# Separate completion semaphores for the four late second-projection weight slabs in a hand-synchronised post-LN transformer layer

A Trainium2 kernel in raw Bass for eight cores, reviewed for correctness before it was run.

## The reference

~~~python
import numpy as np
import jax
import jax.numpy as jnp
def _softmax(x, axis=-1):
    return jax.nn.softmax(x, axis=axis)
def _gelu(x):
    return jax.nn.gelu(x, approximate=True)
def _silu(x):
    return jax.nn.silu(x)
def _sigmoid(x):
    return jax.nn.sigmoid(x)
def _layernorm(x, axis=-1, eps=1e-5):
    m = jnp.mean(x, axis=axis, keepdims=True)
    v = jnp.var(x, axis=axis, keepdims=True)
    return (x - m) / jnp.sqrt(v + eps)
def _scatter_add(tgt, idx, src, axis=0):
    return tgt.at[idx].add(src)
def _segment_sum(src, seg, n):
    return jax.ops.segment_sum(src, seg, n)
kernel_name = 'mk_seq_postln_d1_jaxref_2048_a02b2d'
def setup_inputs(seed: int = 0):
    np.random.seed(seed)
    _w = jnp.asarray
    def _L0_attn_setup():
        import jax, jax.numpy as jnp
        import numpy as np
        B, S, D, H = (4, 2048, 2048, 16)
        DH = D // H
        key = jax.random.key(seed)
        ks = jax.random.split(key, 11)
        p = 0.02
        return {'x': jax.random.normal(ks[0], (B, S, D), jnp.float32), 'Wq': jax.random.normal(ks[1], (D, D), jnp.float32) * p, 'bq': jax.random.normal(ks[2], (D,), jnp.float32) * p, 'Wk': jax.random.normal(ks[3], (D, D), jnp.float32) * p, 'bk': jax.random.normal(ks[4], (D,), jnp.float32) * p, 'Wv': jax.random.normal(ks[5], (D, D), jnp.float32) * p, 'bv': jax.random.normal(ks[6], (D,), jnp.float32) * p, 'Wo': jax.random.normal(ks[7], (D, D), jnp.float32) * p, 'bo': jax.random.normal(ks[8], (D,), jnp.float32) * p, 'spiral_weight': jax.random.normal(ks[9], (H,), jnp.float32), 'helix_rotation': jax.random.normal(ks[10], (D,), jnp.float32)}
    _L0_attn_in = _L0_attn_setup()
    def _L0_ffn_setup():
        import jax, jax.numpy as jnp
        import numpy as np
        L, N, E, H, K = (2048, 8, 2048, 8192, 8)
        key = jax.random.key(seed)
        ks = jax.random.split(key, 6)
        return {'x': jax.random.normal(ks[0], (L, N, E), dtype=jnp.float32), 'proj1': jax.random.normal(ks[1], (H, E), dtype=jnp.float32) * 0.02, 'proj1_bias': jax.random.normal(ks[2], (H,), dtype=jnp.float32) * 0.02, 'proj2': jax.random.normal(ks[3], (E, H), dtype=jnp.float32) * 0.02, 'proj2_bias': jax.random.normal(ks[4], (E,), dtype=jnp.float32) * 0.02, 'gate_w': jax.random.normal(ks[5], (E, K), dtype=jnp.float32)}
    _L0_ffn_in = _L0_ffn_setup()
    _d = {
        "L0_attn_x": _L0_attn_in["x"],
        "L0_attn_Wq": _L0_attn_in["Wq"],
        "L0_attn_bq": _L0_attn_in["bq"],
        "L0_attn_Wk": _L0_attn_in["Wk"],
        "L0_attn_bk": _L0_attn_in["bk"],
        "L0_attn_Wv": _L0_attn_in["Wv"],
        "L0_attn_bv": _L0_attn_in["bv"],
        "L0_attn_Wo": _L0_attn_in["Wo"],
        "L0_attn_bo": _L0_attn_in["bo"],
        "L0_attn_spiral_weight": _L0_attn_in["spiral_weight"],
        "L0_attn_helix_rotation": _L0_attn_in["helix_rotation"],
        "L0_ffn_proj1": _L0_ffn_in["proj1"],
        "L0_ffn_proj1_bias": _L0_ffn_in["proj1_bias"],
        "L0_ffn_proj2": _L0_ffn_in["proj2"],
        "L0_ffn_proj2_bias": _L0_ffn_in["proj2_bias"],
        "L0_ffn_gate_w": _L0_ffn_in["gate_w"],
    }
    _x0 = _d["L0_attn_x"]
    _d["L0_attn_x"] = jax.random.normal(jax.random.fold_in(jax.random.key(seed), 1), (4, 2048, 2048), dtype=_x0.dtype)
    del _x0
    return _d
def reference(L0_attn_x, L0_attn_Wq, L0_attn_bq, L0_attn_Wk, L0_attn_bk, L0_attn_Wv, L0_attn_bv, L0_attn_Wo, L0_attn_bo, L0_attn_spiral_weight, L0_attn_helix_rotation, L0_ffn_proj1, L0_ffn_proj1_bias, L0_ffn_proj2, L0_ffn_proj2_bias, L0_ffn_gate_w):
    def _L0_attn_ref(x, Wq, bq, Wk, bk, Wv, bv, Wo, bo, spiral_weight, helix_rotation):
        import jax, jax.numpy as jnp
        import numpy as np
        B, S, D, H = (4, 2048, 2048, 16)
        DH = D // H
        b, s, d = x.shape
        h, dh = (H, d // H)
        q = (x @ Wq.T + bq).reshape(b, s, h, dh)
        k = (x @ Wk.T + bk).reshape(b, s, h, dh)
        v = (x @ Wv.T + bv).reshape(b, s, h, dh)
        rot = helix_rotation.reshape(h, dh)
        q = q * jnp.cos(rot)
        k = k * jnp.sin(rot)
        scores = jnp.einsum('bshd,bthd->bhst', q, k) / np.sqrt(dh).astype(np.float32)
        scores = scores * spiral_weight[None, :, None, None]
        attn = jax.nn.softmax(scores, axis=-1)
        out = jnp.einsum('bhst,bthd->bshd', attn, v).reshape(b, s, d)
        return out @ Wo.T + bo
    def _L0_ffn_ref(x, proj1, proj1_bias, proj2, proj2_bias, gate_w):
        import jax, jax.numpy as jnp
        import numpy as np
        L, N, E, H, K = (2048, 8, 2048, 8192, 8)
        dst = jnp.argmax(jnp.einsum('lne,ek->lnk', x, gate_w), axis=-1)
        h = jax.nn.gelu(jnp.einsum('lne,he->lnh', x, proj1) + proj1_bias, approximate=False)
        out = jnp.einsum('lnh,eh->lne', h, proj2) + proj2_bias
        del dst
        return out
    x = L0_attn_x
    x = _layernorm(x + _L0_attn_ref(x, L0_attn_Wq, L0_attn_bq, L0_attn_Wk, L0_attn_bk, L0_attn_Wv, L0_attn_bv, L0_attn_Wo, L0_attn_bo, L0_attn_spiral_weight, L0_attn_helix_rotation), axis=-1)
    x = _layernorm(x + _L0_ffn_ref(x, L0_ffn_proj1, L0_ffn_proj1_bias, L0_ffn_proj2, L0_ffn_proj2_bias, L0_ffn_gate_w), axis=-1)
    return x
~~~

## The kernel before

This version failed with a semaphore race:

~~~text
SemaphoreRace: Pool (I-789) increments semaphore 121:s_w4 from 448 to 464 and is not ordered after PE (I-10520)'s wait for it >= 448, which can be met by Pool (I-777) (incremented it to 448) and also by this update: on hardware the wait may pass after either.
~~~

~~~python
import contextlib
import math
import numpy as np
import ml_dtypes
import concourse.bass as bass
import concourse.mybir as mybir
from concourse.bass_utils import run_bass_kernel_spmd
F32 = mybir.dt.float32
BF16 = mybir.dt.bfloat16
AF = mybir.ActivationFunctionType
ALU = mybir.AluOpType
AX = mybir.AxisListType
BF = ml_dtypes.bfloat16
PI = math.pi
RSQRT_DH = 1.0 / math.sqrt(128.0)
EPS = 1e-5
NRING = 6
G_Q, G_K, G_V, G_P1, G_P2 = 0, 16, 32, 48, 112
def ring(g):
    return g % NRING
def ring_full(g):
    return 16 * (g // NRING + 1)
WO_DONE = [(1, 2, 3, 4)] * 2 + [(3, 4, 1, 2)] + [(1, 2, 3, 4)] * 5
TR_BANK = [4, 6, 0, 4, 0, 4, 0, 4]
def build():
    nc = bass.Bass("TRN2", target_bir_lowering=False)
    xt = nc.dram_tensor("xt", [2048, 2048], F32, kind="ExternalInput").ap()
    xn = nc.dram_tensor("xn", [1024, 2048], F32, kind="ExternalInput").ap()
    wqt = nc.dram_tensor("wqt", [16, 128, 2048], F32, kind="ExternalInput").ap()
    wkt = nc.dram_tensor("wkt", [16, 128, 2048], F32, kind="ExternalInput").ap()
    wvt = nc.dram_tensor("wvt", [16, 128, 2048], F32, kind="ExternalInput").ap()
    won = nc.dram_tensor("won", [16, 128, 2048], F32, kind="ExternalInput").ap()
    p1t = nc.dram_tensor("p1t", [64, 128, 2048], F32, kind="ExternalInput").ap()
    p2n = nc.dram_tensor("p2n", [4, 16, 128, 2048], F32, kind="ExternalInput").ap()
    bq2 = nc.dram_tensor("bq2", [128, 16], F32, kind="ExternalInput").ap()
    bk2 = nc.dram_tensor("bk2", [128, 16], F32, kind="ExternalInput").ap()
    bv2 = nc.dram_tensor("bv2", [128, 16], F32, kind="ExternalInput").ap()
    bor = nc.dram_tensor("bor", [1, 2048], F32, kind="ExternalInput").ap()
    b2r = nc.dram_tensor("b2r", [1, 2048], F32, kind="ExternalInput").ap()
    b1b = nc.dram_tensor("b1b", [128, 64], F32, kind="ExternalInput").ap()
    helix2 = nc.dram_tensor("helix2", [128, 16], F32, kind="ExternalInput").ap()
    spiralr = nc.dram_tensor("spiralr", [1, 16], F32, kind="ExternalInput").ap()
    ones_sq = nc.dram_tensor("ones_sq", [128, 128], BF16, kind="ExternalInput").ap()
    ident = nc.dram_tensor("ident", [128, 128], BF16, kind="ExternalInput").ap()
    ones1f = nc.dram_tensor("ones1f", [1, 128], F32, kind="ExternalInput").ap()
    k_scr = nc.dram_tensor("k_scr", [2048, 2048], BF16, kind="Internal").ap()
    v_scr = nc.dram_tensor("v_scr", [16, 2048, 128], BF16, kind="Internal").ap()
    xbo_scr = nc.dram_tensor("xbo_scr", [1024, 2048], F32, kind="Internal").ap()
    x1_scr = nc.dram_tensor("x1_scr", [1024, 2048], F32, kind="Internal").ap()
    r2_scr = nc.dram_tensor("r2_scr", [1024, 512], F32, kind="Internal").ap()
    out = nc.dram_tensor("out", [1024, 2048], F32, kind="ExternalOutput").ap()
    with contextlib.ExitStack() as ctx:
        def sbuf(name, shape, dt, **kw):
            return ctx.enter_context(nc.sbuf_tensor(name, shape, dt, **kw))
        def sem(name):
            return ctx.enter_context(nc.semaphore(name))
        H = sbuf("H", [128, 65536], BF16, is_transpose_dest=True)
        X = sbuf("X", [128, 16384], BF16)
        wslab = [sbuf(f"wslab_{i}", [128, 2048], BF16) for i in range(NRING)]
        b2_bc = sbuf("b2_bc", [128, 2048], F32)
        bo_bc = sbuf("bo_bc", [128, 2048], F32)
        ident_sb = sbuf("ident_sb", [128, 128], BF16)
        ln_st = [sbuf(f"ln_st{i}", [128, 24], F32) for i in range(8)]
        ln_mv = [sbuf(f"ln_mv{i}", [128, 2], F32) for i in range(8)]
        ln_sd = [sbuf(f"ln_sd{i}", [128, 1], F32) for i in range(8)]
        ln_rs = [sbuf(f"ln_rs{i}", [128, 1], F32) for i in range(8)]
        ln_nm = [sbuf(f"ln_nm{i}", [128, 1], F32) for i in range(8)]
        eps_sb = sbuf("eps_sb", [128, 1], F32)
        pool16 = [H[:, i * 2048:(i + 1) * 2048] for i in range(16)]
        pool_q = [H[:, 32768 + i * 1024:32768 + (i + 1) * 1024] for i in range(16)]
        pool_a = [H[:, 49152 + i * 1024:49152 + (i + 1) * 1024] for i in range(16)]
        stage = [X[:, i * 2048:(i + 1) * 2048] for i in range(2)]
        stage2 = [X[:, 4096 + i * 2048:4096 + (i + 1) * 2048] for i in range(2)]
        pt_sb = [X[:, 8192 + i * 1024:8192 + (i + 1) * 1024] for i in range(2)]
        tmp_f = X[:, 10240:12288].bitcast(F32)
        wo_sb = ([H[:, 32768 + i * 2048:32768 + (i + 1) * 2048] for i in range(7)]
                 + [pool16[i] for i in range(9)])
        xb = [H[:, 18432:22528].bitcast(F32), H[:, 22528:26624].bitcast(F32), bo_bc[:]]
        xbo = X[:, 12288:16384].bitcast(F32)
        x1bf = [H[:, 26624 + i * 2048:26624 + (i + 1) * 2048] for i in range(2)]
        hid = [H[:, i * 1024:(i + 1) * 1024] for i in range(64)]
        x1ld = [bo_bc[:, i * 512:(i + 1) * 512] for i in range(4)]
        r2a = [X[:, 8192 + i * 1024:9216 + i * 1024].bitcast(F32) for i in range(8)]
        p2_late = [H[:, 16384 + i * 2048:16384 + (i + 1) * 2048] for i in range(4)]
        r2 = [[H[:, i * 1024:(i + 1) * 1024].bitcast(F32) for i in range(8)],
              [X[:, i * 1024:(i + 1) * 1024].bitcast(F32) for i in range(8)],
              [X[:, 8192 + i * 1024:9216 + i * 1024].bitcast(F32) for i in range(8)],
              [H[:, 8192 + i * 1024:9216 + i * 1024].bitcast(F32) for i in range(8)]]
        helix_sb = sbuf("helix_sb", [128, 16], F32)
        t_a = sbuf("t_a", [128, 16], F32)
        t_b = sbuf("t_b", [128, 16], F32)
        w_sb = sbuf("w_sb", [128, 16], F32)
        cw_sb = sbuf("cw_sb", [128, 16], F32)
        sinv = sbuf("sinv", [128, 16], F32)
        cosv = sbuf("cosv", [128, 16], F32)
        qsc = sbuf("qsc", [128, 16], F32)
        bqs = sbuf("bqs", [128, 16], F32)
        bks = sbuf("bks", [128, 16], F32)
        bq2_sb = sbuf("bq2_sb", [128, 16], F32)
        bk2_sb = sbuf("bk2_sb", [128, 16], F32)
        bv2_sb = sbuf("bv2_sb", [128, 16], F32)
        b1_sb = sbuf("b1_sb", [128, 64], F32)
        spiral_bc = sbuf("spiral_bc", [128, 16], F32)
        spiralr_sb = sbuf("spiralr_sb", [1, 16], F32)
        ones_sq_sb = sbuf("ones_sq_sb", [128, 128], BF16)
        ones1f_sb = sbuf("ones1f_sb", [1, 128], F32)
        qkn = sbuf("qkn", [1, 128], F32)
        negB = sbuf("negB", [128, 1], F32)
        ps = ctx.enter_context(nc.psum_tensor("ps", [128, 4096], F32))
        psA, psB2, psC = ps[:, 0:2048], ps[:, 2048:3072], ps[:, 3072:4096]
        bank = [ps[:, i * 512:(i + 1) * 512] for i in range(8)]
        denraw = stage2[0].bitcast(F32)
        avraw = stage2[1].bitcast(F32)
        s_bias = sem("s_bias")
        s_xt = [sem(f"s_xt{i}") for i in range(16)]
        s_w = [sem(f"s_w{i}") for i in range(NRING)]
        s_kst = [sem("s_kst0"), sem("s_kst1")]
        s_vst = [sem("s_vst0"), sem("s_vst1")]
        s_vt = [sem(f"s_vt{i}") for i in range(16)]
        s_kh = [sem("s_kh0"), sem("s_kh1")]
        s_wo = [sem(f"s_wo{i}") for i in range(16)]
        s_xn, s_xbo = sem("s_xn"), sem("s_xbo")
        s_xb = [sem(f"s_xb{i}") for i in range(3)]
        s_x1w = [sem(f"s_x1w{i}") for i in range(3)]
        s_x1r = [sem(f"s_x1r{i}") for i in range(4)]
        s_r2w = sem("s_r2w")
        s_r2r = sem("s_r2r")
        s_out = sem("s_out")
        pe_spiral, pe_q, pe_qn = sem("pe_spiral"), sem("pe_q"), sem("pe_qn")
        pe_k, pe_kn, pe_negb = sem("pe_k"), sem("pe_kn"), sem("pe_negb")
        pe_v, pe_sc, pe_av = sem("pe_v"), sem("pe_sc"), sem("pe_av")
        pe_wo, pe_wod, pe_tr = sem("pe_wo"), sem("pe_wod"), sem("pe_tr")
        pe_f1, pe_p2, pe_f2 = sem("pe_f1"), sem("pe_p2"), sem("pe_f2")
        a_trig, a_q, a_qsq = sem("a_trig"), sem("a_q"), sem("a_qsq")
        a_k, a_ksq, a_bnd = sem("a_k"), sem("a_ksq"), sem("a_bnd")
        a_negb, a_v, a_exp = sem("a_negb"), sem("a_v"), sem("a_exp")
        a_den, a_sd1, a_x1 = sem("a_den"), sem("a_sd1"), sem("a_x1")
        a_xt, a_gelu, a_sd2 = sem("a_xt"), sem("a_gelu"), sem("a_sd2")
        a_out = sem("a_out")
        d_trig, d_const, d_qn = sem("d_trig"), sem("d_const"), sem("d_qn")
        d_kn, d_bmax, d_bneg = sem("d_kn"), sem("d_bmax"), sem("d_bneg")
        d_av, d_norm, d_r1 = sem("d_av"), sem("d_norm"), sem("d_r1")
        d_mv1, d_nm1, d_x1bf = sem("d_mv1"), sem("d_nm1"), sem("d_x1bf")
        d_r2, d_mv2, d_nm2 = sem("d_r2"), sem("d_mv2"), sem("d_nm2")
        d_out = sem("d_out")
        g_bo, g_out = sem("g_bo"), sem("g_out")
        def pt_buf(h, tc):
            if h == 0:
                return [pt_sb[0], pt_sb[1], pool_a[14], pool_a[15]][tc % 4]
            return pt_sb[tc % 2]
        def half(i, n=1024):
            return slice(i * n, (i + 1) * n)
        block = ctx.enter_context(nc.Block())
        @block.sync
        def _(e):
            for dst, src in ((helix_sb, helix2), (bq2_sb, bq2), (bk2_sb, bk2),
                             (bv2_sb, bv2), (b1_sb, b1b), (spiralr_sb, spiralr),
                             (ones_sq_sb, ones_sq), (ones1f_sb, ones1f),
                             (ident_sb, ident)):
                e.dma_start(out=dst[:], in_=src[:]).then_inc(s_bias, 16)
            e.dma_start(out=b2_bc[:], in_=b2r.to_broadcast([128, 2048])).then_inc(s_bias, 16)
            e.dma_start(out=bo_bc[:], in_=bor.to_broadcast([128, 2048])).then_inc(s_bias, 16)
            for j in range(16):
                e.wait_ge(a_k, 2 * j + 2)
                e.dma_start(out=k_scr[j * 128:(j + 1) * 128, :],
                            in_=stage[j % 2][:]).then_inc(s_kst[j % 2], 16)
            e.wait_ge(s_kst[0], 16)
            e.wait_ge(a_ksq, 32)
            e.dma_start(out=stage2[1][:], in_=k_scr[0:128, :]).then_inc(s_kh[0], 16)
            for j in range(16):
                e.wait_ge(a_v, 2 * j + 2)
                e.dma_start(
                    out=v_scr[:, j * 128:(j + 1) * 128, :].rearrange("tc p c -> p tc c"),
                    in_=stage[j % 2][:].rearrange("p (tc c) -> p tc c", c=128),
                ).then_inc(s_vst[j % 2], 16)
            e.wait_ge(s_vst[0], 128)
            e.wait_ge(s_vst[1], 128)
            e.wait_ge(s_kst[1], 128)
            e.wait_ge(pe_v, 32)
            for tc in range(16):
                e.dma_start_transpose(pool16[tc][:], v_scr[tc]).then_inc(s_vt[tc], 16)
                if tc == 1:
                    e.dma_start(out=stage[1][:], in_=k_scr[128:256, :]).then_inc(s_kh[1], 16)
            for nh in range(2, 16):
                e.wait_ge(pe_sc, 16 * (nh - 1))
                if nh == 2:
                    e.wait_ge(s_kst[0], 128)
                e.dma_start(out=stage[nh % 2][:],
                            in_=k_scr[nh * 128:(nh + 1) * 128, :]).then_inc(s_kh[nh % 2], 16)
            e.wait_ge(s_xbo, 128)
            e.wait_ge(g_bo, 8)
            e.dma_start(out=xb[2], in_=xbo_scr[256:384, :]).then_inc(s_xb[2], 16)
            e.wait_ge(pe_av, 256)
            for s in range(2):
                e.dma_start(out=xb[s], in_=xbo_scr[s * 128:(s + 1) * 128, :]).then_inc(s_xb[s], 16)
            for s in range(8):
                e.wait_ge(a_x1, s + 1)
                e.dma_start(out=x1_scr[s * 128:(s + 1) * 128, :],
                            in_=xb[s % 3]).then_inc(s_x1w[s % 3], 16)
                if s + 3 < 8:
                    e.wait_ge(s_x1w[s % 3], 16 * (s // 3 + 1))
                    e.dma_start(out=xb[s % 3],
                                in_=xbo_scr[(s + 3) * 128:(s + 4) * 128, :],
                                ).then_inc(s_xb[s % 3], 16)
            e.wait_ge(s_x1w[0], 48)
            e.wait_ge(s_x1w[1], 48)
            e.wait_ge(s_x1w[2], 32)
            def x1_load(n):
                p, s = divmod(n, 8)
                e.dma_start(out=x1ld[n % 4],
                            in_=x1_scr[s * 128:(s + 1) * 128, half(p, 512)],
                            ).then_inc(s_x1r[n % 4], 16)
            for n in range(4):
                x1_load(n)
            for n in range(24):
                e.wait_ge(d_r2, n + 1)
                x1_load(n + 4)
                if n < 8:
                    e.dma_start(out=r2_scr[n * 128:(n + 1) * 128, :],
                                in_=r2a[n]).then_inc(s_r2w, 16)
            e.wait_ge(s_r2w, 128)
            e.wait_ge(pe_p2, 50)
            for s in range(8):
                e.dma_start(out=r2[0][s], in_=r2_scr[s * 128:(s + 1) * 128, :],
                            ).then_inc(s_r2r, 16)
            for s in range(8):
                rows = slice(s * 128, (s + 1) * 128)
                if s < 4:
                    e.wait_ge(d_r2, 25 + s)
                    x1_load(28 + s)
                e.wait_ge(d_out, s + 1)
                e.dma_start(out=out[rows, 1536:2048], in_=r2[3][s]).then_inc(s_out, 16)
                e.wait_ge(a_out, 2 * s + 1)
                e.dma_start(out=out[rows, 0:512], in_=r2[0][s]).then_inc(s_out, 16)
                e.wait_ge(g_out, s + 1)
                e.dma_start(out=out[rows, 1024:1536], in_=r2[2][s]).then_inc(s_out, 16)
                e.wait_ge(a_out, 2 * s + 2)
                e.dma_start(out=out[rows, 512:1024], in_=r2[1][s]).then_inc(s_out, 16)
            e.wait_ge(s_out, 512)
        @block.gpsimd
        def _(e):
            def slab(g, src):
                e.dma_start(out=wslab[ring(g)][:], in_=src,
                            max_dma_last_dim=8192).then_inc(s_w[ring(g)], 16)
            for i in range(16):
                e.dma_start(out=pool16[i][:], in_=xt[i * 128:(i + 1) * 128, :],
                            max_dma_last_dim=8192).then_inc(s_xt[i], 16)
            for j in range(16):
                if j >= 6:
                    e.wait_ge(pe_q, j - 5)
                slab(G_Q + j, wqt[j])
            for j in range(16):
                if j < 6:
                    e.wait_ge(pe_q, 11 + j)
                else:
                    e.wait_ge(pe_k, 2 * (j - 5))
                slab(G_K + j, wkt[j])
                if j < 8:
                    rows = slice(j * 128, (j + 1) * 128)
                    if j == 0:
                        e.wait_ge(s_bias, 176)
                    else:
                        e.wait_ge(s_xbo, 16 * j)
                    e.dma_start(out=xbo, in_=xn[rows, :]).then_inc(s_xn, 16)
                    e.wait_ge(s_xn, 16 * (j + 1))
                    e.tensor_add(xbo, xbo, bo_bc[:]).then_inc(g_bo, 1)
                    e.wait_ge(g_bo, j + 1)
                    e.dma_start(out=xbo_scr[rows, :], in_=xbo).then_inc(s_xbo, 16)
            for j in range(16):
                if j < 6:
                    e.wait_ge(pe_k, 2 * (11 + j))
                else:
                    e.wait_ge(pe_v, 2 * (j - 5))
                slab(G_V + j, wvt[j])
            for d in range(16):
                if d < 7:
                    e.wait_ge(pe_sc, 32 * (d + 1))
                else:
                    e.wait_ge(pe_av, 240 + d - 6)
                e.dma_start(out=wo_sb[d], in_=won[d], max_dma_last_dim=8192).then_inc(s_wo[d], 16)
            for n in range(6):
                e.wait_ge(pe_v, 2 * (11 + n))
                slab(G_P1 + n, p1t[n])
            for n in range(6, 64):
                e.wait_ge(pe_f1, n - 5)
                slab(G_P1 + n, p1t[n])
            for n in range(60):
                if n < 6:
                    e.wait_ge(pe_f1, 59 + n)
                else:
                    e.wait_ge(pe_p2, n - 5)
                slab(G_P2 + n, p2n[n // 16][n % 16])
            e.wait_ge(pe_p2, 54)
            for i in range(4):
                e.dma_start(out=p2_late[i], in_=p2n[3][12 + i],
                            max_dma_last_dim=8192).then_inc(s_w[ring(G_P2 + 60 + i)], 16)
            for s in range(8):
                e.wait_ge(d_nm2, s + 1)
                e.tensor_scalar(r2[2][s], r2[2][s], ln_rs[s][:], ln_nm[s][:],
                                ALU.mult, ALU.add).then_inc(g_out, 1)
        @block.tensor
        def _(t):
            t.wait_ge(s_bias, 176)
            t.matmul(psC[:, 0:16], ones1f_sb[:], spiralr_sb[:], start=True,
                     stop=True).then_inc(pe_spiral, 1)
            def q_norm(j):
                t.wait_ge(a_qsq, j + 1)
                if j > 0:
                    t.wait_ge(d_qn, j)
                t.matmul(psC[0:1, 0:512], ones_sq_sb[:, 0:1], pt_sb[0][:, 0:512],
                         start=True, stop=True)
                t.matmul(psC[0:1, 512:1024], ones_sq_sb[:, 0:1],
                         pt_sb[0][:, 512:1024], start=True,
                         stop=True).then_inc(pe_qn, 1)
            def k_norm(n):
                t.wait_ge(a_ksq, n + 1)
                if n > 0:
                    t.wait_ge(d_kn, n)
                else:
                    t.wait_ge(d_qn, 16)
                o = (n % 2) * 1024
                t.matmul(psC[0:1, 0:512], ones_sq_sb[:, 0:1],
                         stage2[0][:, o:o + 512], start=True, stop=True)
                t.matmul(psC[0:1, 512:1024], ones_sq_sb[:, 0:1],
                         stage2[0][:, o + 512:o + 1024], start=True,
                         stop=True).then_inc(pe_kn, 1)
            def proj_tile(w, rq, x0, done, first=False):
                for i in range(16):
                    if first:
                        t.wait_ge(s_xt[i], 16)
                    for sc in range(2):
                        ins = t.matmul(
                            psA[:, rq * 1024 + sc * 512:rq * 1024 + (sc + 1) * 512],
                            w[:, i * 128:(i + 1) * 128],
                            pool16[i][:, x0 + sc * 512:x0 + (sc + 1) * 512],
                            start=(i == 0), stop=(i == 15))
                ins.then_inc(done, 1)
            for j in range(16):
                t.wait_ge(s_w[ring(G_Q + j)], ring_full(G_Q + j))
                if j >= 2:
                    t.wait_ge(a_q, j - 1)
                proj_tile(wslab[ring(G_Q + j)], j % 2, 0, pe_q, first=(j == 0))
                if j == 1:
                    t.wait_ge(d_const, 1)
                if j > 0:
                    q_norm(j - 1)
            q_norm(15)
            for n in range(32):
                j, hf = divmod(n, 2)
                if hf == 0:
                    t.wait_ge(s_w[ring(G_K + j)], ring_full(G_K + j))
                if n < 2:
                    t.wait_ge(a_q, 15 + n)
                else:
                    t.wait_ge(a_k, n - 1)
                proj_tile(wslab[ring(G_K + j)], hf, hf * 1024, pe_k)
                if n > 0:
                    k_norm(n - 1)
            k_norm(31)
            t.wait_ge(d_bneg, 1)
            t.matmul(psC[:, 0:1], ones1f_sb[:], qkn[0:1, 114:115], start=True,
                     stop=True).then_inc(pe_negb, 1)
            for n in range(32):
                j, hf = divmod(n, 2)
                if hf == 0:
                    t.wait_ge(s_w[ring(G_V + j)], ring_full(G_V + j))
                if n < 2:
                    t.wait_ge(a_k, 31 + n)
                else:
                    t.wait_ge(a_v, n - 1)
                proj_tile(wslab[ring(G_V + j)], hf, hf * 1024, pe_v)
            def den_av(h, tc):
                pt = pt_buf(h, tc)
                t.wait_ge(a_exp, h * 16 + tc + 1)
                if h == 0:
                    t.wait_ge(s_vt[tc], 16)
                    if tc == 0:
                        t.wait_ge(a_negb, 1)
                elif tc == 0:
                    t.wait_ge(a_den, h)
                    t.wait_ge(d_av, h)
                for sc in range(2):
                    t.matmul(psC[:, half(sc, 512)], ones_sq_sb[:],
                             pt[:, half(sc, 512)], start=(tc == 0), stop=(tc == 15))
                for sc in range(2):
                    ins = t.matmul(psB2[:, half(sc, 512)],
                                   pool16[tc][:, h * 128:(h + 1) * 128],
                                   pt[:, half(sc, 512)],
                                   start=(tc == 0), stop=(tc == 15))
                ins.then_inc(pe_av, 1)
            for h in range(16):
                kh = stage2[1] if h == 0 else stage[h % 2]
                t.wait_ge(s_kh[h % 2], 16 * (h // 2 + 1))
                for tc in range(16):
                    r = tc % 2
                    n = h * 16 + tc
                    if n >= 2:
                        t.wait_ge(a_exp, n - 1)
                    else:
                        t.wait_ge(a_v, 31 + tc)
                    for sc in range(2):
                        ins = t.matmul(
                            psA[:, r * 1024 + sc * 512:r * 1024 + (sc + 1) * 512],
                            kh[:, tc * 128:(tc + 1) * 128],
                            pool_q[h][:, half(sc, 512)], start=True, stop=True)
                    ins.then_inc(pe_sc, 1)
                    if tc > 0:
                        den_av(h, tc - 1)
                den_av(h, 15)
            def transposes(s, b0):
                t.wait_ge(d_x1bf, s + 1)
                for k in range(2):
                    dst = bank[b0 + k].bitcast(BF16)
                    for i in range(8):
                        c = (k * 8 + i) * 128
                        ins = t.transpose(dst[:, i * 128:(i + 1) * 128],
                                          x1bf[s % 2][:, c:c + 128], ident_sb[:])
                    ins.then_inc(pe_tr, 1)
            for d in range(16):
                t.wait_ge(s_wo[d], 16)
                t.wait_ge(d_norm, d + 1)
                for s in range(2):
                    if d == 0:
                        if s == 0:
                            t.wait_ge(a_exp, 256)
                        else:
                            t.wait_ge(a_den, 16)
                            t.wait_ge(d_av, 16)
                    for c in range(4):
                        ins = t.matmul(bank[s * 4 + c], pool_a[d][:, half(s, 128)],
                                       wo_sb[d][:, half(c, 512)],
                                       start=(d == 0), stop=(d == 15))
                        if d == 15:
                            ins.then_inc(pe_wo, 1)
            for s in range(2, 8):
                for c in ((2, 3, 0, 1) if s == 2 else range(4)):
                    b = (s % 2) * 4 + c
                    t.wait_ge(d_r1, 4 * (s - 2) + c + 1)
                    if s == 2 and c == 1:
                        t.wait_ge(d_r1, 6)
                        transposes(0, 4)
                    if s == 3 and c % 2 == 0:
                        t.wait_ge(a_xt, 2 + c)
                    if s > 3 and c == 0:
                        t.wait_ge(a_xt, 2 * (s - 1))
                    for d in range(16):
                        ins = t.matmul(bank[b], pool_a[d][:, half(s, 128)],
                                       wo_sb[d][:, half(c, 512)],
                                       start=(d == 0), stop=(d == 15))
                    ins.then_inc(pe_wo, 1)
                    if s == 2 and c == 1:
                        t.wait_ge(d_r1, 8)
                        transposes(1, 6)
                    if s > 2 and c == 1:
                        transposes(s - 1, TR_BANK[s - 1])
            def f1(ho, c, b):
                g = G_P1 + ho
                for i in range(16):
                    ins = t.matmul(bank[b], wslab[ring(g)][:, half(i, 128)],
                                   X[:, i * 1024 + c * 512:i * 1024 + (c + 1) * 512],
                                   start=(i == 0), stop=(i == 15))
                return ins
            t.wait_ge(s_w[ring(G_P1)], ring_full(G_P1))
            t.wait_ge(a_xt, 14)
            f1(0, 0, 0)
            t.wait_ge(s_w[ring(G_P1 + 1)], ring_full(G_P1 + 1))
            f1(1, 0, 2)
            t.wait_ge(d_r1, 32)
            transposes(7, TR_BANK[7])
            t.wait_ge(a_xt, 16)
            f1(0, 1, 1).then_inc(pe_f1, 1)
            f1(1, 1, 3).then_inc(pe_f1, 1)
            for ho in range(2, 64):
                g = G_P1 + ho
                b0 = 2 * (ho % 4)
                t.wait_ge(s_w[ring(g)], ring_full(g))
                if ho >= 4:
                    t.wait_ge(a_gelu, ho - 3)
                for i in range(16):
                    for c in range(2):
                        ins = t.matmul(bank[b0 + c], wslab[ring(g)][:, half(i, 128)],
                                       X[:, i * 1024 + c * 512:i * 1024 + (c + 1) * 512],
                                       start=(i == 0), stop=(i == 15))
                ins.then_inc(pe_f1, 1)
            for p in range(4):
                groups = ([[2 * i, 2 * i + 1] for i in range(8)] if p < 3 else
                          [[2 * i, 2 * i + 1] for i in range(4)] + [list(range(8, 16))])
                for slabs in groups:
                    for s in range(8):
                        if slabs[0] == 0:
                            if p == 0:
                                if s % 2 == 0:
                                    t.wait_ge(a_gelu, 61 + s // 2)
                            else:
                                t.wait_ge(d_r2, 8 * (p - 1) + s + 1)
                        for sl in slabs:
                            g = G_P2 + p * 16 + sl
                            if s == 0:
                                t.wait_ge(s_w[ring(g)], ring_full(g))
                            w = p2_late[sl - 12] if p == 3 and sl >= 12 else wslab[ring(g)]
                            for i in range(4):
                                k = sl * 4 + i
                                ins = t.matmul(bank[s], hid[k][:, half(s, 128)],
                                               w[:, half(i, 512)],
                                               start=(k == 0), stop=(k == 63))
                            if s == 7:
                                ins.then_inc(pe_p2, 1)
                            elif sl == 15:
                                ins.then_inc(pe_f2, 1)
        @block.scalar
        def _(a):
            a.wait_ge(d_trig, 1)
            a.activation(out=sinv[:], in_=w_sb[:], func=AF.Sin)
            a.drain()
            a.activation(out=cosv[:], in_=cw_sb[:], func=AF.Sin).then_inc(a_trig, 1)
            a.wait_ge(d_const, 1)
            for j in range(16):
                a.wait_ge(pe_q, j + 1)
                a.activation(out=pool_q[j][:], in_=psA[:, half(j % 2)],
                             func=AF.Identity, scale=qsc[:, j:j + 1],
                             bias=bqs[:, j:j + 1]).then_inc(a_q, 1)
                a.drain()
                if j > 0:
                    a.wait_ge(pe_qn, j)
                a.activation(out=pt_sb[0][:], in_=pool_q[j][:],
                             func=AF.Square).then_inc(a_qsq, 1)
            for n in range(32):
                j, hf = divmod(n, 2)
                a.wait_ge(pe_k, n + 1)
                if hf == 0 and j >= 2:
                    a.wait_ge(s_kst[j % 2], 16 * (j // 2))
                a.activation(out=stage[j % 2][:, half(hf)], in_=psA[:, half(hf)],
                             func=AF.Identity, scale=sinv[:, j:j + 1],
                             bias=bks[:, j:j + 1]).then_inc(a_k, 1)
                a.drain()
                if n > 0:
                    a.wait_ge(pe_kn, n)
                a.activation(out=stage2[0][:, half(hf)], in_=stage[j % 2][:, half(hf)],
                             func=AF.Square).then_inc(a_ksq, 1)
            a.wait_ge(d_bmax, 1)
            a.activation(out=qkn[0:1, 113:114], in_=qkn[0:1, 112:113],
                         func=AF.Sqrt).then_inc(a_bnd, 1)
            a.wait_ge(pe_negb, 1)
            a.activation(out=negB[:], in_=psC[:, 0:1], func=AF.Copy).then_inc(a_negb, 1)
            for n in range(32):
                j, hf = divmod(n, 2)
                a.wait_ge(pe_v, n + 1)
                if hf == 0:
                    if j >= 2:
                        a.wait_ge(s_vst[j % 2], 16 * (j // 2))
                    else:
                        a.wait_ge(s_kst[j], 128)
                a.activation(out=stage[j % 2][:, half(hf)], in_=psA[:, half(hf)],
                             func=AF.Identity, bias=bv2_sb[:, j:j + 1]).then_inc(a_v, 1)
            a.wait_ge(s_vst[0], 128)
            a.wait_ge(s_vst[1], 128)
            a.wait_ge(pe_v, 32)
            a.activation(out=qkn[0:1, 121:122], in_=qkn[0:1, 120:121], func=AF.Exp)
            a.wait_ge(a_negb, 1)
            for h in range(16):
                for tc in range(16):
                    n = h * 16 + tc
                    a.wait_ge(pe_sc, n + 1)
                    if h == 0:
                        if tc >= 4:
                            a.wait_ge(pe_av, n - 3)
                    else:
                        a.wait_ge(pe_av, n - 1)
                    a.activation(out=pt_buf(h, tc)[:], in_=psA[:, half(tc % 2)],
                                 func=AF.Exp, bias=negB[:]).then_inc(a_exp, 1)
                a.wait_ge(pe_av, 16 * h + 16)
                if h > 0:
                    a.wait_ge(d_norm, h)
                a.activation(out=denraw[:, 0:1024], in_=psC[:],
                             func=AF.Copy).then_inc(a_den, 1)
            def xt_copy(s):
                for k in range(2):
                    a.wait_ge(pe_tr, 2 * s + k + 1)
                    a.activation(
                        out=X[:, k * 8192:(k + 1) * 8192].rearrange(
                            "p (i c) -> p i c", c=1024)[:, :, half(s, 128)],
                        in_=bank[TR_BANK[s] + k].bitcast(BF16).rearrange(
                            "p (i c) -> p i c", c=128),
                        func=AF.Copy).then_inc(a_xt, 1)
            for s in range(8):
                if s > 2:
                    xt_copy(s - 1)
                a.wait_ge(d_mv1, s + 1)
                a.activation(out=ln_sd[s][:], in_=ln_mv[s][:, 1:2], func=AF.Sqrt,
                             bias=eps_sb[:]).then_inc(a_sd1, 1)
                a.wait_ge(d_x1bf, s + 1)
                if s == 7:
                    xt_copy(7)
                a.activation(out=xb[s % 3], in_=xb[s % 3], func=AF.Identity,
                             scale=ln_rs[s][:], bias=ln_nm[s][:]).then_inc(a_x1, 1)
                if s == 1:
                    xt_copy(0)
                    xt_copy(1)
            for ho in range(64):
                a.wait_ge(pe_f1, ho + 1)
                if ho == 18:
                    a.wait_ge(s_x1w[0], 48)
                    a.wait_ge(s_x1w[1], 48)
                a.activation(out=hid[ho], in_=ps[:, half(ho % 4)], func=AF.Gelu,
                             bias=b1_sb[:, ho:ho + 1]).then_inc(a_gelu, 1)
            for s in range(8):
                a.wait_ge(d_mv2, s + 1)
                a.activation(out=ln_sd[s][:], in_=ln_mv[s][:, 1:2], func=AF.Sqrt,
                             bias=eps_sb[:]).then_inc(a_sd2, 1)
                a.wait_ge(d_nm2, s + 1)
                for c in range(2):
                    a.activation(out=r2[c][s], in_=r2[c][s], func=AF.Identity,
                                 scale=ln_rs[s][:], bias=ln_nm[s][:]).then_inc(a_out, 1)
        @block.vector
        def _(v):
            v.wait_ge(s_bias, 176)
            v.memset(eps_sb[:], EPS)
            v.wait_ge(pe_spiral, 1)
            v.tensor_copy(spiral_bc[:], psC[:, 0:16])
            v.drain()
            v.tensor_single_scalar(t_a[:], helix_sb[:], PI, ALU.is_gt)
            v.drain()
            v.scalar_tensor_tensor(t_b[:], t_a[:], -2 * PI, helix_sb[:],
                                   ALU.mult, ALU.add)
            v.drain()
            v.tensor_single_scalar(t_a[:], t_b[:], -PI, ALU.is_lt)
            v.drain()
            v.scalar_tensor_tensor(w_sb[:], t_a[:], 2 * PI, t_b[:], ALU.mult, ALU.add)
            v.drain()
            v.tensor_single_scalar(t_b[:], w_sb[:], PI / 2, ALU.add)
            v.drain()
            v.tensor_single_scalar(t_a[:], t_b[:], PI, ALU.is_gt)
            v.drain()
            v.scalar_tensor_tensor(cw_sb[:], t_a[:], -2 * PI, t_b[:],
                                   ALU.mult, ALU.add).then_inc(d_trig, 1)
            v.wait_ge(a_trig, 1)
            v.scalar_tensor_tensor(qsc[:], cosv[:], RSQRT_DH, spiral_bc[:],
                                   ALU.mult, ALU.mult)
            v.drain()
            v.tensor_mul(bqs[:], bq2_sb[:], qsc[:])
            v.drain()
            v.memset(qkn[0:1, 120:121], EPS)
            v.drain()
            v.tensor_mul(bks[:], bk2_sb[:], sinv[:]).then_inc(d_const, 1)
            for j in range(16):
                v.wait_ge(pe_qn, j + 1)
                v.tensor_reduce(qkn[0:1, j:j + 1], psC[0:1, 0:1024], AX.X,
                                ALU.max).then_inc(d_qn, 1)
            for n in range(32):
                j, hf = divmod(n, 2)
                v.wait_ge(pe_kn, n + 1)
                v.tensor_reduce(qkn[0:1, 16 + 32 * hf + j:17 + 32 * hf + j],
                                psC[0:1, 0:1024], AX.X, ALU.max).then_inc(d_kn, 1)
            v.drain()
            v.tensor_max(qkn[0:1, 80:96], qkn[0:1, 16:32], qkn[0:1, 48:64])
            v.drain()
            v.tensor_mul(qkn[0:1, 96:112], qkn[0:1, 0:16], qkn[0:1, 80:96])
            v.drain()
            v.tensor_reduce(qkn[0:1, 112:113], qkn[0:1, 96:112], AX.X,
                            ALU.max).then_inc(d_bmax, 1)
            v.wait_ge(a_bnd, 1)
            v.tensor_single_scalar(qkn[0:1, 114:115], qkn[0:1, 113:114], -1.0,
                                   ALU.mult).then_inc(d_bneg, 1)
            for h in range(16):
                v.wait_ge(pe_av, 16 * h + 16)
                v.tensor_copy(avraw[:, 0:1024], psB2[:]).then_inc(d_av, 1)
                v.drain()
                v.wait_ge(a_den, h + 1)
                v.reciprocal(tmp_f[:], denraw[:, 0:1024])
                v.drain()
                v.tensor_mul(pool_a[h][:], avraw[:, 0:1024],
                             tmp_f[:]).then_inc(d_norm, 1)
                v.drain()
            for s in range(8):
                v.wait_ge(s_xb[s % 3], 16 * (s // 3 + 1))
                for c in range(4):
                    v.wait_ge(pe_wo, 4 * s + WO_DONE[s][c])
                    v.tensor_add(xb[s % 3][:, half(c, 512)], bank[(s % 2) * 4 + c],
                                 xb[s % 3][:, half(c, 512)]).then_inc(d_r1, 1)
                    v.drain()
                    v.bn_stats(ln_st[s][:, c * 6:(c + 1) * 6], xb[s % 3][:, half(c, 512)])
                v.drain()
                v.bn_aggr(ln_mv[s][:], ln_st[s][:]).then_inc(d_mv1, 1)
                v.wait_ge(a_sd1, s + 1)
                v.reciprocal(ln_rs[s][:], ln_sd[s][:])
                v.drain()
                v.scalar_tensor_tensor(ln_nm[s][:], ln_mv[s][:, 0:1], -1.0, ln_rs[s][:],
                                       ALU.mult, ALU.mult)
                v.drain()
                if s >= 2:
                    v.wait_ge(pe_tr, 2 * (s - 1))
                v.tensor_scalar(x1bf[s % 2], xb[s % 3], ln_rs[s][:], ln_nm[s][:],
                                ALU.mult, ALU.add).then_inc(d_x1bf, 1)
            def add_b2(n):
                v.wait_ge(s_x1r[n % 4], 16 * (n // 4 + 1))
                v.tensor_add(x1ld[n % 4], x1ld[n % 4], b2_bc[:, half(n // 8, 512)])
            for p in range(4):
                acc = r2a if p == 0 else r2[p]
                for s in range(8):
                    n = p * 8 + s
                    if s % 4 == 0:
                        for k in range(4):
                            add_b2(n + k)
                        v.drain()
                    if s < 7:
                        v.wait_ge(pe_f2, 7 * p + s + 1)
                    else:
                        v.wait_ge(pe_p2, 16 * p + 16)
                    if p == 2 and s == 0:
                        v.wait_ge(s_r2w, 128)
                    v.tensor_add(acc[s], bank[s], x1ld[n % 4]).then_inc(d_r2, 1)
                    v.drain()
                    v.bn_stats(ln_st[s][:, p * 6:(p + 1) * 6], acc[s])
                    if p == 3:
                        if s == 0:
                            v.wait_ge(s_r2r, 128)
                        v.drain()
                        v.bn_aggr(ln_mv[s][:], ln_st[s][:]).then_inc(d_mv2, 1)
                        v.wait_ge(a_sd2, s + 1)
                        v.reciprocal(ln_rs[s][:], ln_sd[s][:])
                        v.drain()
                        v.scalar_tensor_tensor(ln_nm[s][:], ln_mv[s][:, 0:1], -1.0,
                                               ln_rs[s][:], ALU.mult,
                                               ALU.mult).then_inc(d_nm2, 1)
                        v.drain()
                        v.tensor_scalar(r2[3][s], r2[3][s], ln_rs[s][:], ln_nm[s][:],
                                        ALU.mult, ALU.add).then_inc(d_out, 1)
    return nc
def stage_inputs(L0_attn_x, L0_attn_Wq, L0_attn_bq, L0_attn_Wk, L0_attn_bk,
                 L0_attn_Wv, L0_attn_bv, L0_attn_Wo, L0_attn_bo,
                 L0_attn_spiral_weight, L0_attn_helix_rotation,
                 L0_ffn_proj1, L0_ffn_proj1_bias, L0_ffn_proj2,
                 L0_ffn_proj2_bias, L0_ffn_gate_w):
    f = np.float32
    p2 = np.asarray(L0_ffn_proj2, f)
    def slabs(W, oc, ec):
        A = np.asarray(W, f).T
        return np.ascontiguousarray(
            A.reshape(ec, 128, oc, 128).transpose(2, 1, 0, 3)
        ).reshape(oc, 128, ec * 128)
    shared = {
        "wqt": slabs(L0_attn_Wq, 16, 16),
        "wkt": slabs(L0_attn_Wk, 16, 16),
        "wvt": slabs(L0_attn_Wv, 16, 16),
        "won": np.ascontiguousarray(np.asarray(L0_attn_Wo, f).T).reshape(16, 128, 2048),
        "p1t": slabs(L0_ffn_proj1, 64, 16),
        "p2n": np.ascontiguousarray(
            p2.T.reshape(16, 4, 128, 4, 512).transpose(3, 0, 2, 1, 4)
        ).reshape(4, 16, 128, 2048),
        "bq2": np.ascontiguousarray(np.asarray(L0_attn_bq, f).reshape(16, 128).T),
        "bk2": np.ascontiguousarray(np.asarray(L0_attn_bk, f).reshape(16, 128).T),
        "bv2": np.ascontiguousarray(np.asarray(L0_attn_bv, f).reshape(16, 128).T),
        "bor": np.asarray(L0_attn_bo, f).reshape(1, 2048),
        "b2r": np.asarray(L0_ffn_proj2_bias, f).reshape(1, 2048),
        "b1b": np.ascontiguousarray(
            np.asarray(L0_ffn_proj1_bias, f).reshape(64, 128).T),
        "helix2": np.ascontiguousarray(
            np.asarray(L0_attn_helix_rotation, f).reshape(16, 128).T),
        "spiralr": np.asarray(L0_attn_spiral_weight, f).reshape(1, 16),
        "ones_sq": np.ones((128, 128), BF),
        "ident": np.eye(128, dtype=BF),
        "ones1f": np.ones((1, 128), f),
    }
    x = np.asarray(L0_attn_x, f)
    in_maps = []
    for c in range(8):
        b, half = divmod(c, 2)
        xtb = x[b].T
        own = xtb[:, half * 1024:(half + 1) * 1024]
        other = xtb[:, (1 - half) * 1024:(2 - half) * 1024]
        xt_c = np.ascontiguousarray(np.concatenate([own, other], axis=1))
        m = dict(shared)
        m["xt"] = xt_c
        m["xn"] = np.ascontiguousarray(x[b][half * 1024:(half + 1) * 1024])
        in_maps.append(m)
    return in_maps
def kernel(**inputs):
    in_maps = stage_inputs(**inputs)
    nc = build()
    res = run_bass_kernel_spmd(nc, in_maps, core_ids=list(range(8)))
    out = np.empty((4, 2048, 2048), np.float32)
    for c in range(8):
        b, half = divmod(c, 2)
        out[b, half * 1024:(half + 1) * 1024, :] = res.results[c]["out"]
    return out
~~~

## The change

The kernel runs one attention block, a GELU feed-forward block and two layer norms on eight cores, each core owning 1024 tokens. Weights stream through a six-slot ring guarded by `s_w`. In the last feed-forward pass the final four slabs go into the freed `hid` region (`p2_late`) instead of the ring. This version gives those four loads their own semaphores `s_wl[0..3]`, and TensorE waits on them, so each `s_w` counter follows only real ring slots.

~~~diff
--- before.py
+++ after.py
@@ -118,8 +118,9 @@
         s_vst = [sem("s_vst0"), sem("s_vst1")]
         s_vt = [sem(f"s_vt{i}") for i in range(16)]
         s_kh = [sem("s_kh0"), sem("s_kh1")]
         s_wo = [sem(f"s_wo{i}") for i in range(16)]
+        s_wl = [sem(f"s_wl{i}") for i in range(4)]
         s_xn, s_xbo = sem("s_xn"), sem("s_xbo")
         s_xb = [sem(f"s_xb{i}") for i in range(3)]
         s_x1w = [sem(f"s_x1w{i}") for i in range(3)]
         s_x1r = [sem(f"s_x1r{i}") for i in range(4)]
@@ -292,9 +293,9 @@
                 slab(G_P2 + n, p2n[n // 16][n % 16])
             e.wait_ge(pe_p2, 54)
             for i in range(4):
                 e.dma_start(out=p2_late[i], in_=p2n[3][12 + i],
-                            max_dma_last_dim=8192).then_inc(s_w[ring(G_P2 + 60 + i)], 16)
+                            max_dma_last_dim=8192).then_inc(s_wl[i], 16)
             for s in range(8):
                 e.wait_ge(d_nm2, s + 1)
                 e.tensor_scalar(r2[2][s], r2[2][s], ln_rs[s][:], ln_nm[s][:],
                                 ALU.mult, ALU.add).then_inc(g_out, 1)
@@ -495,9 +496,12 @@
                                 t.wait_ge(d_r2, 8 * (p - 1) + s + 1)
                         for sl in slabs:
                             g = G_P2 + p * 16 + sl
                             if s == 0:
-                                t.wait_ge(s_w[ring(g)], ring_full(g))
+                                if p == 3 and sl >= 12:
+                                    t.wait_ge(s_wl[sl - 12], 16)
+                                else:
+                                    t.wait_ge(s_w[ring(g)], ring_full(g))
                             w = p2_late[sl - 12] if p == 3 and sl >= 12 else wslab[ring(g)]
                             for i in range(4):
                                 k = sl * 4 + i
                                 ins = t.matmul(bank[s], hid[k][:, half(s, 128)],
~~~

## The check

The check is the build for the chip, then a run in the instruction-level simulator with its race detector on. The run must end, and the outputs must be finite and agree with the reference within bounds. The ways it can end:

A. it passes
B. a data race: two accesses to the same memory (SBUF, PSUM or DRAM) that nothing orders, a PSUM bank conflict among them
C. a semaphore race: a wait that different increments can meet, or an increment or clear that is not ordered with a wait and can change what the wait sees
D. deadlock or hang: instructions wait on each other for ever, whether the build finds the cycle, the simulator stops, or the run times out
E. NaN or inf turns up in an output or on the way
F. wrong values: finite, but they differ from the reference by more than the check allows
G. a read of memory that was never written or still holds another tile's data, or an access out of bounds
H. the build refuses the kernel: no space, an operand or instruction that the hardware rules do not allow, or a check of the builder such as low-precision accumulation
I. the chip stops the program with an error

## The review, before the run

**The reported race.** Slab g=166 (p=3, sl=6) has ring 4 and `ring_full` 448. The first late load was g=172, also ring 4, and took the counter to 464. It was released by `e.wait_ge(pe_p2, 54)`, which proves only that sl 0–5 are done, so the wait for 448 was still open. The late loads now use `then_inc(s_wl[i], 16)`. Each `s_wl` gets one increment and has one wait, `t.wait_ge(s_wl[sl - 12], 16)`. That pair is closed.

**Remaining `s_w` traffic.** The g values run contiguously from 0 to 171, so `ring_full(g) = 16*(g//6+1)` matches the increments.
- P2 slab n≥6 waits `pe_p2 >= n-5`, so slab n-6 was waited for and consumed.
- For n<6, `pe_f1 >= 59+n` covers g=106+n, the same ring slot.
- P1 slabs 0–5 wait `pe_v >= 2*(11+n)`, covering g=42+n.
- The last group needs slabs 56–59 together. They need `pe_p2` 51 to 54, all reached before that group starts, so there is no cycle.

**Late buffer.** `p2_late` is H[16384:24576], which is hid[16..23], read by sl 4 and 5. `pe_p2 >= 54` is 48+6, so both are finished. The remaining matmuls read hid[24..63]. `r2[0]` is H[0:8192], loaded after `pe_p2 >= 50`. `r2[3]` is H[8192:16384], written after `pe_f2 >= 22+s`. None overlap.

**Other DMA semaphores.** The Trainium skill ("DMA: Bandwidth & Descriptors") says DMAs in flight on one semaphore can fill each other's count.
- `s_x1r[n%4]`: load n+4 follows `d_r2 >= n+1`, which follows VectorE's wait for load n. Loads 28–31 follow `d_r2 >= 25+s`. Safe.
- `s_r2w`, `s_r2r`, `s_bias` and `s_out` have only full-count waits: 128, 128, 176 (11 loads) and 512 (32 stores).
- `s_kst`, `s_vst`, `s_kh`, `s_xb` and `s_x1w` are each reused only after a consumer has passed its earlier wait.

**PSUM.** In each pass bank s holds one group, with start at k=0 and stop at k=63. Passes 1–3 wait `d_r2 >= 8*(p-1)+s+1` before restarting bank s. VectorE drains bank s while TensorE moves to s+1. For s=7 it waits `pe_p2 >= 16p+16`, which is 64 on the last pass and is reached at sl=15.

**Final layer norm.** VectorE waits `s_r2r` 128 before `d_mv2`, so ScalarE's read of `r2[0]` is ordered through it. `ln_rs` is drained before `d_nm2`. `r2[2]` reuses r2a's bytes after `s_r2w` 128. Sync's tail loop blocks x1 loads 29–31 behind earlier stores. Those need only rows s≤2, while VectorE needs the loads at s=4, so there is no deadlock.

**Resources.** The named semaphores number 125 before and 129 now. `s_w4` is the 22nd created and was number 121, so numbering starts near 100 and the new set ends near 228, below 256. No SBUF is added.

**Numerics.** The exp bias is the global Cauchy bound, about 15 with these inputs. exp(-15) to exp(-30) is normal in fp32 and bf16, so no denominator reaches zero. `p2n`, `won` and the V transpose have the expected layouts. The output columns map p=0..3 to 0, 512, 1024 and 1536. Statistics, the residual and layer-norm outputs stay fp32; bf16 matmul error is a few thousandths on unit-variance output.

**Least trusted place.** The tail from the late loads to `s_out`. The earlier failure names an increment there, so probably nothing after it had been exercised, and no output had been compared. Every ordering traced there has a line behind it.

Chances: A 0.82, B 0.05, C 0.04, D 0.02, E 0.01, F 0.03, G 0.01, H 0.01, I 0.01.

Forecast: A.

## The result

The version passed the check. It also gave the right result on a Trainium2 chip.

## Why

Two results decide the main point. The earlier version failed on a single named race, and the diff changes only which semaphores the late loads raise and TensorE waits on. With that change the check passed.

**The late slabs.** Slab g=166 (p=3, sl=6) falls on ring 4 and waits for `ring_full` = 16·28 = 448. The load of g=172 also falls on ring 4 and used to raise that counter to 464. Pool's only gate was `e.wait_ge(pe_p2, 54)`: 48 from the first three passes plus slabs 0 to 5. Slab 6 comes later in TensorE's order, so its wait could still be open, and either increment could have met it. Now each late load does `.then_inc(s_wl[i], 16)`, and `t.wait_ge(s_wl[sl - 12], 16)` is the only wait on that semaphore. One increment of 16 can meet it.

**Both halves were needed.** `s_w[4]` now ends at 448. Had TensorE kept `ring_full(172)` = 464, it would have waited for ever. Had only TensorE been changed, nothing would have raised `s_wl`. Neither was run.

**Later `pe_p2` gates would not have served all four loads.** By the same arithmetic, such a gate for g=174 on ring 0 would have to prove that slab 8's wait had passed. Slab 8's `pe_p2` increment comes at `s == 7` of the last group, and that group needs all four late slabs while s is still 0. Pool, waiting for that count before the load, and TensorE, waiting for the load before raising the count, would have blocked each other. This was not run.

**The bytes under the late slabs.** `p2_late` covers H[16384:24576], which is hid[16] to hid[23]. Those are read only by slabs 4 and 5 of each pass, and `pe_p2 >= 54` proves slab 5 of the last pass finished. A count of 53 alone would not prove slab 5's reads of hid[20] to hid[23] at `s == 7` finished. So 54 is enough for the data, though it was not enough for the shared counter.

**Neighbouring buffers.** `r2[0]` fills H[0:8192] after `e.wait_ge(pe_p2, 50)`, when slabs 0 and 1 of the last pass are done. `r2[3]` fills H[8192:16384] after VectorE's `pe_f2` wait (its `pe_p2` wait for row 7), which follows a row's whole last group. `r2[2]` reuses r2a's bytes after `v.wait_ge(s_r2w, 128)`.

**The output tail.** VectorE cannot start row 4 of the last pass until Sync's x1 loads 28 to 31 have landed. Load 31 sits behind the stores of rows 0 to 2, which need VectorE, ScalarE and Pool work for those rows and nothing from row 4. Had load 31 been placed behind row 4's store, the two would have waited on each other (not run).

**PSUM.** Each later pass restarts bank s only after `t.wait_ge(d_r2, 8 * (p - 1) + s + 1)`, so VectorE has emptied it.

**What the evidence does not settle.** The message names one pair, on ring 4. Slots 5, 0 and 1 had the same overlap by counting, but no run shows them flagged. The passing runs do not test how much each other wait contributes. The size of the softmax bound and of the bf16 error is not shown beyond agreement within the check's bounds.

## On a chip

A simulator pass leaves open the timing with which DMA engines finish; the Trainium skill's DMA page ("DMA: Bandwidth & Descriptors") says that two in-flight DMAs on one semaphore can satisfy a wait before the earlier data has fully landed. The chip result shown was right, but it covers only the timing that occurred, so the ordering still rests on the code's waits and the race detector.

## The review in hindsight

The forecast was right. The deciding step was to place slab 166 and load 172 on the same ring, then see that `pe_p2 >= 54` "proves only that sl 0–5 are done". From there it counted one increment and one wait for each `s_wl`, and checked that the shortened ring still matched `ring_full(g)` up to g=171. That showed the repair was complete on both engines and had not left a wait without its increment.

The check that the last group needs slabs 56 to 59 together was also useful, because a load gated on that group's own `pe_p2` counts would have closed a cycle.

One real weakness is that `s_kst`, `s_vst`, `s_kh`, `s_xb` and `s_x1w` were passed in a single sentence with no line quoted. The lines bear it out: ScalarE's `a.wait_ge(s_kst[j % 2], 16 * (j // 2))`, for example, precedes the `a_k` increment that releases the next store on that semaphore. The softmax bound of "about 15" was likewise stated without derivation.

## What to carry to other kernels

When a counter guards a ring and the earlier load on it may still be in flight, check that the gate for each new increment proves the earlier wait on that counter has passed; a gate that only proves the destination bytes are free may be too weak. A load into a buffer outside the ring can take its own semaphore, as here, with the producer and the consumer changed together. Then recount the ring's final value against its last remaining wait. The skill's DMA page gives the same rule: one semaphore per in-flight slot, not one per stream.
